# State-space mixer, routed experts, multi-head attention and quantised feed-forward layer

A Trainium2 kernel in raw Bass, and a series of changes to it. Each change is traced through the code, then its result is given.

The kernel runs five instruction streams, one per engine, over 1024 tokens in four stages: a state-space scan over 16 states, a two-choice expert layer, attention and a quantised feed-forward layer. `skewed` staggers the stages of a stream, so that in round r a stage with offset s handles item r - s with buffer (r - s) % 2. Attention covers 32 units of four heads: `turn_qk` and `copy_qk` transpose queries and keys into `qkt`, `mask_k` spreads the keys into zeroed `kmask` blocks, `row_scores` and `maxima` find row maxima, `shift` writes them into `qst`, and `key_scores`, `exps`, `weigh_v` and `norm_o` finish the softmax. Scores and sums pass through PSUM banks, and the operands lie in `weights` and, most of them double-buffered, in `work`. Counting semaphores order every exchange between engines.

## The inputs

The reference program's inputs, by name, type and shape:

~~~text
x: float32 [4, 256, 256]
ctx_1024: float32 [4, 256, 128]
fside_BxSx2_0: float32 [4, 256, 2]
L0_xattn_in_proj_w: float32 [256, 128]
L0_xattn_conv_w: float32 [256, 1, 4]
L0_xattn_conv_b: float32 [256]
L0_xattn_x_proj_w: float32 [40, 256]
L0_xattn_dt_proj_w: float32 [256, 8]
L0_xattn_dt_proj_b: float32 [256]
L0_xattn_A_log: float32 [256, 16]
L0_xattn_D: float32 [256]
L0_ffn_w_gate: float32 [8, 256]
L0_ffn_w1: float32 [8, 704, 256]
L0_ffn_w2: float32 [8, 256, 704]
L0_ffn_w3: float32 [8, 704, 256]
L1_xattn_Wq: float32 [256, 256]
L1_xattn_Wkv: float32 [128, 512]
L1_xattn_Wout: float32 [256, 256]
L1_xattn_bout: float32 [256]
L1_ffn_ln_w: float32 [256]
L1_ffn_ln_b: float32 [256]
L1_ffn_W1: float32 [1024, 256]
L1_ffn_b1: float32 [1024]
L1_ffn_W2: float32 [256, 1024]
L1_ffn_b2: float32 [256]
~~~

## The kernel

This version passes the check below. Parts that the changes do not touch are left out, as marked.

~~~python
from contextlib import ExitStack
from functools import partial
import numpy as np
import concourse.bass as bass
from concourse import mybir
P = 128
B, L, H = 4, 256, 256
T = B * L
NT = T // P
CTX = 128
DI, NST, DTR, TAPS = 256, 16, 8, 4
ND = DI // P
PADL = L + TAPS - 1
E, I = 8, 704
IC = I // 2
KI = (I + P - 1) // P
SLOT_TILES = (2 * T + E * (P - 1)) // P
NHEAD, HD = 32, 8
HPU = 4
UNITS = B * NHEAD // HPU
HS = 32
F = 4 * H
BLK = 32
LUTN = 129
EPS = 1e-5
MAGIC = 12582912.0
F32, BF16, F16 = mybir.dt.float32, mybir.dt.bfloat16, mybir.dt.float16
I32, U32 = mybir.dt.int32, mybir.dt.uint32
ALU = mybir.AluOpType
ACT = mybir.ActivationFunctionType
AX = mybir.AxisListType
LOG1P = (2.00000002, 0.6666624, 0.40026449, 0.27953006, 0.28165458)
def _columns(*sizes):
    at, out = 0, {}
    for name, n in sizes:
        out[name] = (at, at + n)
        at += n
    return out, at
MIX, MIX_N = _columns(("in_proj", DI), ("x_proj_bc", ND * 96), ("x_proj_dt", ND * DTR), ("conv_w", ND * TAPS),
                      ("conv_b", ND), ("dt_b", ND), ("skip", ND), ("a_log", ND * NST))
CON, CON_N = _columns(("ident", P), ("lut", LUTN), ("lut_key", LUTN), ("expert_order", NT * E),
                      ("tile_index", SLOT_TILES + 1), ("ones", E), ("freq", NT * 8), ("rope_sign", NT * 8))
LATE, LATE_N = _columns(("wq", 2 * H), ("wkv", 2 * H), ("wout", 2 * H), ("bout", H), ("ln_w", H), ("ln_b", H),
                        ("b1", F), ("b2", H))
ROUTE, ROUTE_N = _columns(("w_gate", 2 * E), ("pos", NT * 8))
def need(eng, sem, value):
    if not isinstance(value, int) or value > 0:
        eng.wait_ge(sem, value)
def skewed(eng, count, stages):
    late = max(s for s, _ in stages)
    first = late + late % 2 + 2
    loops = (count - first) // 2
    def peeled(r):
        for s, stage in stages:
            if 0 <= r - s < count:
                stage(r - s, (r - s) % 2)
    for r in range(first):
        peeled(r)
    with eng.Fori(0, loops) as v:
        for j in range(2):
            for s, stage in stages:
                stage(v * 2 + (first + j - s), (j - s) % 2)
    for r in range(first + 2 * loops, count + late):
        peeled(r)
def build(nc, x, ctx_t, mix, dt_proj, route, w13, w2, late, ffn_w1, ffn_w2, con, con16, bc_select, ident_b, out,
          upto=4):
    routed = nc.dram_tensor("routed_rows", (SLOT_TILES * P, H), F32, kind="Internal").ap()
    expert_out = nc.dram_tensor("expert_rows", (SLOT_TILES * P, H), F32, kind="Internal").ap()
    with ExitStack() as ctx:
        def sb(name, shape, dt=F32):
            return ctx.enter_context(nc.sbuf_tensor(name, shape, dt))
        def sem(name):
            return ctx.enter_context(nc.semaphore(name))
        ps = ctx.enter_context(nc.psum_tensor("ps", [P, 8, 512], F32))
# ... lines 75 to 100 left out
            def __init__(self, base, at=0):
                self.base, self.at = base, at
            def __call__(self, n, dt=F32):
                words = n if dt in (F32, I32, U32) else (n + 1) // 2
                got = self.base[:, self.at:self.at + words]
                self.at += words
                assert self.at <= self.base.shape[1], (self.at, self.base.shape)
                return got if dt == F32 else got.bitcast(dt)
        def col(table, tensor, name, a=0, b=None):
            lo, hi = table[name]
            return tensor[:, lo + a:(hi if b is None else lo + b)]
        ident = col(CON, cons, "ident")
        ident16, before16, ones16 = (cons16[:, i * P:(i + 1) * P] for i in range(3))
        EARLY = 5
# ... lines 115 to 126 left out
        dtl = c(T)
        c2 = Carve(weights, EARLY * W13E + 16 * P)
        c2.at = EARLY * W13E + 16 * P + T // 2 + 3 * ND * T
        xpad = c2(ND * B * PADL).rearrange("p (d b l) -> p d b l", d=ND, b=B)
        conv = c2(ND * T).rearrange("p (d t) -> p d t", d=ND)
        c3 = Carve(weights, EARLY * W13E + 16 * P + T // 2 + 3 * ND * T)
        sp_abs, sp_exp, sp_rec = (c3(ND * T) for _ in range(3))
        sp_relu = c3(ND * T)
        c3b = Carve(work, 3 * T)
        rem = c3b(T)
        sp_s, sp_s2 = sp_rec, sp_abs
        in_x, in_mix, in_misc, in_con, in_late, in_ffnw, out_done, zeroed = map(
            sem, ("in_x", "in_mix", "in_misc", "in_con", "in_late", "in_ffnw", "out_done", "zeroed"))
        in_w = sem("in_w")
        ln_stats, ln_mv, ln_sd, ln_out, ln_chain = map(sem, ("ln_stats", "ln_mv", "ln_sd", "ln_out", "ln_chain"))
        dve_step, act_step = sem("dve_step"), sem("act_step")
        zero_pad, proj_mm, proj_copied, conv_done, u_done = map(
            sem, ("zero_pad", "proj_mm", "proj_copied", "conv_done", "u_done"))
        xproj_mm, bc_top, dtl_copied, dt_mm, sp_parts, sp_sq, bc_split, dt_ready, a_ready = map(
            sem, ("xproj_mm", "bc_top", "dtl_copied", "dt_mm", "sp_parts", "sp_sq", "bc_split", "dt_ready", "a_ready"))
        b_mm, c_mm, c_copied, decay_done, drive_done, scan_done, prod_done, y_mm = map(
            sem, ("b_mm", "c_mm", "c_copied", "decay_done", "drive_done", "scan_done", "prod_done", "y_mm"))
        gate_done, gated, yt_mm, mixed = map(sem, ("gate_done", "gated", "yt_mm", "mixed"))
        xnt_mm, xnt_copied, logit_mm, picked, rank_mm, slots_ready, scattered = map(
            sem, ("xnt_mm", "xnt_copied", "logit_mm", "picked", "rank_mm", "slots_ready", "scattered"))
        wt_mm, wt_copied, wquant = map(sem, ("wt_mm", "wt_copied", "wquant"))
        row_in = [sem(f"row_in{i}") for i in range(2)]
        row_out = [sem(f"row_out{i}") for i in range(2)]
        row_mm, rowt_copied, up_mm, silu_done, h_done, ht_mm, ht_copied, down_mm, down_copied = map(
            sem, ("row_mm", "rowt_copied", "up_mm", "silu_done", "h_done", "ht_mm", "ht_copied", "down_mm",
                  "down_copied"))
        gathered = [sem(f"gathered{i}") for i in range(4)]
        combined = sem("combined")
        stack_zero, kv_mm, v_copied, roped, cast_hi, stacked, q_mm, rope_tab, sin_done = map(
            sem, ("stack_zero", "kv_mm", "v_copied", "roped", "cast_hi", "stacked", "q_mm", "rope_tab", "sin_done"))
        masked = sem("masked")
        t1_mm, t1_copied, mx_mm, mx_done, shift_done, t2_mm, t2_copied, s_mm, exp_done, v_unit = map(
            sem, ("t1_mm", "t1_copied", "mx_mm", "mx_done", "shift_done", "t2_mm", "t2_copied", "s_mm", "exp_done",
                  "v_unit"))
        pv_mm, o_copied, ot_mm, o_norm, at_mm, at_copied, wo_mm, attn_done = map(
            sem, ("pv_mm", "o_copied", "ot_mm", "o_norm", "at_mm", "at_copied", "wo_mm", "attn_done"))
        o_rec, shift_hi, fq_chain, f2_chain, hq_ready = map(
            sem, ("o_rec", "shift_hi", "fq_chain", "f2_chain", "hq_ready"))
        hq_mm, hq_copied, f1_mm, f1_done, gelu_done, fq_done, ft_mm, ft_copied, f2_mm, f2_done = map(
            sem, ("hq_mm", "hq_copied", "f1_mm", "f1_done", "gelu_done", "fq_done", "ft_mm", "ft_copied", "f2_mm",
                  "f2_done"))
        c = Carve(work)
        rt = [c(NT * E) for _ in range(12)]
        rt_lut = c(NT * LUTN)
        mask16 = c(NT * E, F16)
        small = [c(NT) for _ in range(6)]
        cum = c(4 * E)
# ... lines 179 to 183 left out
        fw_scr = [c(64) for _ in range(4)]
        c = Carve(work, xnt_at)
        xg = [c(H) for _ in range(2)]
        xgt = [c(2 * P) for _ in range(2)]
        silu_h = [c(I) for _ in range(2)]
        hbuf = [c(I) for _ in range(2)]
        c = Carve(work)
        ht = [c(KI * P).rearrange("p (j s) -> p j s", j=KI) for _ in range(2)]
        yrow = [c(H) for _ in range(2)]
        assert c.at <= xnt_at
        fw_raw = [weights[:, (EARLY + m) * W13E:(EARLY + m) * W13E + 2048] for m in range(2)]
        c = Carve(weights)
        gat = [[c(H) for _ in range(2)] for _ in range(4)]
        late_s = c(LATE_N)
        late_end = c.at
        qst = c(UNITS * 2 * P, F16).rearrange("p (u t r) -> p u t r", u=UNITS, t=2)
        kst = c(UNITS * 2 * P, F16).rearrange("p (u t r) -> p u t r", u=UNITS, t=2)
        vst = c(UNITS * 2 * P).rearrange("p (u t r) -> p u t r", u=UNITS, t=2)
        rope_a = c(NT * H)
        rope_b = c(NT * H)
        xnt3 = c(2 * T).rearrange("p (k t) -> p k t", k=2)
        cos8, sin8, ang = c(NT * 8), c(NT * 8), c(2 * NT * 8)
        ang2 = c(2 * NT * 8)
        c = Carve(work)
        qkt = [c(4 * P, F16) for _ in range(2)]
        q2t = [c(2 * P, F16) for _ in range(2)]
        kmask = [c(HPU * L, F16).rearrange("p (j k) -> p j k", j=HPU) for _ in range(2)]
        pexp = [c(HPU * 2 * L) for _ in range(2)]
        vu = [c(2 * P).rearrange("p (t r) -> p t r", t=2) for _ in range(2)]
        ost = [c(L) for _ in range(2)]
        mx = [c(2 * HPU) for _ in range(2)]
        nml = c(2 * HPU)
        orec = c(2 * HPU)
        attn = rope_b.rearrange("p (t u r) -> p t u r", t=2, u=UNITS)
        attnt = xnt3
        c = Carve(weights, late_end)
        xb = c(NT * H, BF16).rearrange("p (t h) -> p t h", t=NT)
        hn = c(NT * H)
# ... lines 222 to 232 left out
        r4 = [c(H, BF16) for _ in range(2)]
        bank16 = [ps[:, b, :].bitcast(F16) for b in range(8)]
        bankb = [ps[:, b, :].bitcast(BF16) for b in range(8)]
        block = ctx.enter_context(nc.Block())
        QN = 2
        @block.sync
        def _(sp):
            sp.dma_start(ctxt[:], ctx_t).then_inc(in_mix, 16)
            sp.dma_start(mixp[:], mix).then_inc(in_mix, 16)
            sp.dma_start(dtp[0:DTR, :], dt_proj).then_inc(in_mix, 16)
            sp.dma_start(xa[:], x.rearrange("(t p) h -> p t h", p=P)).then_inc(in_x, 16)
            sp.dma_start(sel, bc_select).then_inc(in_misc, 16)
            sp.dma_start(cons[:], con).then_inc(in_con, 16)
            sp.dma_start(cons16[:], con16).then_inc(in_con, 16)
            sp.dma_start(identb[:], ident_b).then_inc(in_con, 16)
            sp.dma_start(routep[:], route).then_inc(in_con, 16)
            if upto >= 2:
                for e in range(EARLY):
                    sp.dma_start(w13s[:, e].rearrange("p m k n -> p (m k n)"), w13[e]).then_inc(in_w, 16)
                sp.wait_ge(zero_pad, 3)
                sp.dma_start(routed.rearrange("(i p) h -> p i h", p=P),
                             zrow[:].unsqueeze(1).broadcast_to([P, SLOT_TILES, H])).then_inc(zeroed, 16)
                sp.wait_ge(mixed, B)
                for m, src in enumerate((ffn_w1, ffn_w2)):
                    sp.dma_start(fw_raw[m], src).then_inc(in_ffnw, 16)
                for e in range(E):
                    sp.dma_start(w2s[:, e].rearrange("p j n -> p (j n)"), w2[e]).then_inc(in_w, 16)
                for e in range(EARLY + 2, E):
                    sp.dma_start(w13s[:, e].rearrange("p m k n -> p (m k n)"), w13[e]).then_inc(in_w, 16)
                sp.wait_ge(wquant, QN)
                for e in range(EARLY, EARLY + 2):
                    sp.dma_start(w13s[:, e].rearrange("p m k n -> p (m k n)"), w13[e]).then_inc(in_w, 16)
                sp.wait_ge(scattered, 32 * NT)
                def load_rows(i, b):
                    need(sp, row_mm, i - 1)
                    sp.dma_start(xg[b], routed[bass.ds(i * P, P), :]).then_inc(row_in[b], 16)
                def store_rows(i, b):
                    sp.wait_ge(down_copied, i + 1)
                    sp.dma_start(expert_out[bass.ds(i * P, P), :], yrow[b]).then_inc(row_out[b], 16)
                skewed(sp, SLOT_TILES, [(0, load_rows), (3, store_rows)])
            if upto >= 3:
                sp.wait_ge(down_mm, SLOT_TILES)
                sp.dma_start(late_s, late).then_inc(in_late, 16)
            if upto < 4:
                sp.wait_ge([None, mixed, combined, attn_done][upto], [None, B, NT, NT][upto])
                sp.dma_start(out.rearrange("(t p) h -> p t h", p=P), xa[:]).then_inc(out_done, 16)
                sp.wait_ge(out_done, 16)
            else:
                with sp.Fori(0, NT) as t:
                    sp.wait_ge(f2_done, t + 1)
                    sp.dma_start(out[bass.ds(t * P, P), :], xa[:, bass.ds(t, 1), :].rearrange("p a h -> p (a h)")) \
                      .then_inc(out_done, 16)
                sp.wait_ge(out_done, 16 * NT)
        @block.gpsimd
        def _(pool):
            nc.gpsimd.memset(xpad[:, :, :, 0:TAPS - 1], 0.0).then_inc(zero_pad, 1)
            nc.gpsimd.memset(bcst, 0.0).then_inc(zero_pad, 1)
            nc.gpsimd.memset(zrow[:], 0.0).then_inc(zero_pad, 1)
            def times_c(n, b):
                pool.wait_ge(c_copied, n + 1)
                for d in range(ND):
                    pool.wait_ge(scan_done, n * ND + (d + 1))
                    nc.gpsimd.tensor_tensor(state[b][d], state[b][d], crow[b], ALU.mult).then_inc(prod_done, 1)
            skewed(pool, NST, [(0, times_c)])
            if upto < 2:
                return
            pool.wait_ge(zeroed, 16)
            pool.wait_ge(slots_ready, 1)
            pool.wait_ge(ln_out, 2 * NT)
            for t in range(NT):
                for s in range(2):
                    pool.indirect_dma_start(
                        routed, bass.IndirectOffsetOnAxis(ap=slots_i[:, s, t:t + 1].bitcast(U32), axis=0),
                        xn[:, t, :], None).then_inc(scattered, 16)
            for b in range(2):
                pool.wait_ge(row_out[b], 16 * ((SLOT_TILES + 1 - b) // 2))
            pool.wait_ge(down_mm, SLOT_TILES)
            for t in range(NT):
                need(pool, combined, t - 3)
                for s in range(2):
                    pool.indirect_dma_start(
                        gat[t % 4][s], None, expert_out,
                        bass.IndirectOffsetOnAxis(ap=slots_i[:, s, t:t + 1].bitcast(U32), axis=0),
                        ).then_inc(gathered[t % 4], 16)
            if upto < 3:
                return
            nc.gpsimd.memset(kst.rearrange("p u t r -> p (u t r)").bitcast(U32), 0).then_inc(stack_zero, 1)
            nc.gpsimd.memset(vst.rearrange("p u t r -> p (u t r)").bitcast(U32), 0).then_inc(stack_zero, 1)
            nc.gpsimd.memset(qst.rearrange("p u t r -> p (u t r)").bitcast(U32), 0).then_inc(stack_zero, 1)
            pool.wait_ge(stack_zero, 3)
            nc.gpsimd.memset(kst.rearrange("p u t (j r) -> p (u t j) r", r=HS)[:, :, 24:26], 1.0) \
              .then_inc(stack_zero, 1)
            nc.gpsimd.memset(vst.rearrange("p u t (j r) -> p (u t j) r", r=HS)[:, :, 8:9], 1.0) \
              .then_inc(stack_zero, 1)
            for b in range(2):
                nc.gpsimd.memset(kmask[b].rearrange("p j k -> p (j k)").bitcast(U32), 0).then_inc(stack_zero, 1)
            pool.wait_ge(v_copied, NT)
            pool.wait_ge(stack_zero, 7)
            def copy_v(n, b):
                pool.wait_ge(masked, HPU * min(n + 3, UNITS) if isinstance(n, int) else n * HPU + 3 * HPU)
                need(pool, pv_mm, n - 1)
                nc.gpsimd.tensor_copy(vu[b], vst[:, bass.ds(n, 1)].rearrange("p a t r -> p (a t) r")) \
                  .then_inc(v_unit, 1)
            def mask_k(n, b):
                need(pool, v_unit, n - 2)
                pool.wait_ge(t1_copied, n + 1)
                for j in range(HPU):
                    need(pool, masked, n * HPU + j)
                    need(pool, s_mm, HPU * (n - 2) + (j + 1) if not isinstance(n, int) or n >= 2 else 0)
                    r = slice(j * HS, (j + 1) * HS)
                    nc.gpsimd.tensor_copy(kmask[b][r, j, :].bitcast(U32), qkt[b][r, 2 * P:4 * P].bitcast(U32)) \
                      .then_inc(masked, 1)
            skewed(pool, UNITS, [(0, mask_k), (2, copy_v)])
        @block.tensor
        def _(pe):
            mm = nc.tensor.matmul
            pe.wait_ge(in_mix, 48)
            for d in range(ND):
                for h in range(2):
                    last = mm(ps[:, 2 * d + h, :], col(MIX, mixp, "in_proj", d * P, (d + 1) * P),
                              ctxt[:, h * 512:(h + 1) * 512], start=True, stop=True)
                last.then_inc(proj_mm, 1)
            for d in range(ND):
                pe.wait_ge(u_done, d + 1)
                for h in range(2):
                    uh = u[:, d, h * 512:(h + 1) * 512]
                    mm(ps[0:96, 4 + h, :], col(MIX, mixp, "x_proj_bc", d * 96, (d + 1) * 96), uh,
                       start=(d == 0), stop=(d == ND - 1))
                    last = mm(ps[0:DTR, 6 + h, :], col(MIX, mixp, "x_proj_dt", d * DTR, (d + 1) * DTR), uh,
                              start=(d == 0), stop=(d == ND - 1))
            last.then_inc(xproj_mm, 1)
            pe.wait_ge(dtl_copied, 1)
            for d in range(ND):
                for h in range(2):
                    last = mm(ps[:, 2 * d + h, :], dtp[0:DTR, d * P:(d + 1) * P], dtl[0:DTR, h * 512:(h + 1) * 512],
                              start=True, stop=True)
                last.then_inc(dt_mm, 1)
            pe.wait_ge(sp_parts, 2 * ND)
# ... lines 371 to 373 left out
            def spread(n, b):
                need(pe, drive_done, 2 * n)
                lhs = sel[:, bass.ds(n * P, P)]
                for h in range(2):
                    last = mm(ps[:, h, :], lhs, bcst[:, h * 512:(h + 1) * 512], start=True, stop=True)
                last.then_inc(b_mm, 1)
                need(pe, c_copied, n)
# ... lines 381 to 384 left out
            def add_y(n, b):
                for d in range(ND):
                    pe.wait_ge(prod_done, n * ND + (d + 1))
                    for h in range(2):
                        last = mm(ps[:, 4 + 2 * d + h, :], ident, state[b][d][:, h * 512:(h + 1) * 512],
                                  start=isinstance(n, int) and n == 0, stop=isinstance(n, int) and n == NST - 1)
                    last.then_inc(y_mm, 1)
# ... lines 392 to 440 left out
            def expert_of(i):
                return pe.value_load(tile_expert[0:1, bass.ds(i, 1)], min_val=0, max_val=E - 1)
            def turn_rows(i, b):
                pe.wait_ge(row_in[b], (i // 2) * 16 + 16 if isinstance(i, int) else (i - b) * 8 + 16)
                need(pe, rowt_copied, i)
                for k in range(2):
                    last = nc.tensor.transpose(ps[:, 6, k * P:(k + 1) * P], xg[b][:, k * P:(k + 1) * P], ident)
                last.then_inc(row_mm, 1)
# ... lines 449 to 468 left out
            def down(i, b):
# ... lines 470 to 472 left out
                for j in range(KI):
                    w = min(P, I - j * P)
                    last = mm(ps[:, 7, 0:H], ht[b][0:w, j, :],
                              w2s[0:w, bass.ds(e, 1), j, :].rearrange("p a n -> p (a n)"),
                              start=(j == 0), stop=(j == KI - 1))
                last.then_inc(down_mm, 1)
            skewed(pe, SLOT_TILES, [(2, turn_h), (0, turn_rows), (1, up), (2, down)])
            if upto < 3:
                return
            pe.wait_ge(in_late, 16)
            pe.wait_ge(down_copied, SLOT_TILES)
            for t in range(NT):
                last = mm(ps[:, t, :], ctxt[:, t * P:(t + 1) * P], col(LATE, late_s, "wkv"), start=True, stop=True)
                last.then_inc(kv_mm, 1)
            pe.wait_ge(roped, 1)
            transpose_normed(0, 3 * NT)
            pe.wait_ge(xnt_copied, 4)
            for t in range(NT):
                for k in range(2):
                    last = mm(ps[:, 4 + t // 2, (t % 2) * H:(t % 2 + 1) * H], xnt3[:, k, t * P:(t + 1) * P],
                              col(LATE, late_s, "wq", k * H, (k + 1) * H), start=(k == 0), stop=(k == 1))
            last.then_inc(q_mm, 1)
            pe.wait_ge(stacked, 2)
            pe.wait_ge(roped, 2)
            def turn_qk(n, b):
                need(pe, t2_copied, n - 1)
                need(pe, t1_copied, n)
                for a, st in enumerate((qst, kst)):
                    for t in range(2):
                        last = mm(ps[:, 6, (2 * a + t) * P:(2 * a + t + 1) * P],
                                  st[:, bass.ds(n, 1), t, :].rearrange("p a r -> p (a r)"), ident16,
                                  start=(a + t == 0), stop=(a + t == 3), skip_group_check=True)
                last.then_inc(t1_mm, 1)
            def row_scores(n, b, half):
                pe.wait_ge(t1_copied, n + 1)
                pe.wait_ge(masked, HPU * n + 2 * half + 2)
                need(pe, mx_done, 2 * n + half - 1)
                for t in range(2):
                    last = mm(ps[:, 2 * half + t, :], qkt[b][:, t * P:(t + 1) * P],
                              kmask[b][:, 2 * half:2 * half + 2, :].rearrange("p j k -> p (j k)"),
                              start=True, stop=True)
                last.then_inc(mx_mm, 1)
            def turn_q(n, b):
                pe.wait_ge(shift_done, n + 1)
                pe.wait_ge(t1_copied, n + 2 if not isinstance(n, int) else min(n + 2, UNITS))
                need(pe, t2_copied, n)
                for t in range(2):
                    last = mm(ps[:, 6, t * P:(t + 1) * P], qst[:, bass.ds(n, 1), t, :].rearrange("p a r -> p (a r)"),
                              ident16, start=(t == 0), stop=(t == 1), skip_group_check=True)
                last.then_inc(t2_mm, 1)
            def key_scores(n, b, half):
                pe.wait_ge(t2_copied, n + 1)
                for j in range(2 * half, 2 * half + 2):
                    need(pe, exp_done, HPU * n + (j - 1))
                    for t in range(2):
                        last = mm(ps[:, 4 + j % 2, t * L:(t + 1) * L], kmask[b][:, j, t * P:(t + 1) * P],
                                  q2t[b], start=(t == 0), stop=(t == 1), skip_group_check=True)
                    last.then_inc(s_mm, 1)
            def weigh_v(n, b):
                pe.wait_ge(exp_done, HPU * n + HPU)
                pe.wait_ge(v_unit, n + 1)
                need(pe, o_norm, n)
                for t in range(2):
                    for j in range(HPU):
                        last = mm(ps[j * HS:(j + 1) * HS, 7, 0:L], vu[b][:, t, j * HS:(j + 1) * HS],
                                  pexp[b][:, (j * 2 + t) * L:(j * 2 + t + 1) * L], start=(t == 0), stop=(t == 1),
                                  skip_group_check=True)
                last.then_inc(pv_mm, 1)
            def turn_o(n, b):
                pe.wait_ge(o_copied, n + 1)
                for t in range(2):
                    last = nc.tensor.transpose(ps[:, 7, L + t * P:L + (t + 1) * P], ost[b][:, t * P:(t + 1) * P],
                                               ident)
                last.then_inc(ot_mm, 1)
            skewed(pe, UNITS, [(2, turn_q), (1, partial(row_scores, half=0)), (4, turn_o),
                               (2, partial(key_scores, half=0)), (0, turn_qk), (1, partial(row_scores, half=1)),
                               (2, partial(key_scores, half=1)), (3, weigh_v)])
            pe.wait_ge(o_norm, UNITS)
            pe.wait_ge(mx_done, 2 * UNITS)
            for k in range(2):
                for t in range(NT):
                    last = nc.tensor.transpose(
                        ps[:, 2 * k + t // 4, (t % 4) * P:(t % 4 + 1) * P],
                        attn[:, t % 2, (t // 2) * 8 + 4 * k:(t // 2) * 8 + 4 * k + 4, :]
                        .rearrange("p u r -> p (u r)"), ident)
                last.then_inc(at_mm, 1)
            pe.wait_ge(at_copied, 2)
            for t in range(NT):
                for k in range(2):
                    last = mm(ps[:, 4 + t // 2, (t % 2) * H:(t % 2 + 1) * H], attnt[:, k, t * P:(t + 1) * P],
                              col(LATE, late_s, "wout", k * H, (k + 1) * H), start=(k == 0), stop=(k == 1))
            last.then_inc(wo_mm, 1)
# ... lines 565 to 573 left out
            def widen(t, b):
                need(pe, f1_done, t - 1)
                for h in range(2):
                    for k in range(2):
                        last = mm(ps[:, 2 * b + h, :], hqt[:, k, bass.ds(t * P, P)], w1q[:, k, h * 512:(h + 1) * 512],
                                  start=(k == 0), stop=(k == 1))
                last.then_inc(f1_mm, 1)
            def turn_f(t, b):
                pe.wait_ge(fq_done, t + 1)
                need(pe, ft_copied, t - 1)
                for j in range(F // P):
                    last = nc.tensor.transpose(bankb[4 + b][:, j * P:(j + 1) * P], gq[b][:, j * P:(j + 1) * P],
                                               identb[:])
                last.then_inc(ft_mm, 1)
            def narrow(t, b):
                pe.wait_ge(ft_copied, t + 1)
                need(pe, f2_done, t - 1)
                for j in range(F // P):
                    last = mm(ps[:, 6 + b, 0:H], gqt[b][:, j, :], w2q[:, j, :], start=(j == 0),
                              stop=(j == F // P - 1))
                last.then_inc(f2_mm, 1)
            skewed(pe, NT, [(0, widen), (1, turn_f), (2, narrow)])
        @block.scalar
        def _(act):
            A = nc.scalar.activation
            ln_round = [0]
            def deviation():
                ln_round[0] += 1
                act.wait_ge(ln_mv, NT * ln_round[0])
                A(sd[:], mv[:, :, 1], ACT.Sqrt, bias=eps_t).then_inc(ln_sd, 1)
# ... lines 604 to 634 left out
            def decays(n, b):
                for d in range(ND):
                    need(act, scan_done, ND * (n - 2) + (d + 1) if not isinstance(n, int) or n >= 2 else 0)
                    A(decay[b][d], dts[:, d, :], ACT.Exp, scale=acoef[:, bass.ds(n + d * NST, 1)]) \
                        .then_inc(decay_done, 1)
            def copy_c(n, b):
                act.wait_ge(c_mm, n + 1)
                need(act, prod_done, ND * (n - 1))
                A(crow[b], ps[:, 2:4, :], ACT.Copy).then_inc(c_copied, 1)
# ... lines 644 to 646 left out
            def copy_normed(dst, bank, seen):
                for k in range(2):
                    act.wait_ge(xnt_mm, seen + k + 1)
                    A(dst[:, k, :], ps[:, bank + 2 * k:bank + 2 * k + 2, :], ACT.Copy).then_inc(xnt_copied, 1)
# ... lines 651 to 662 left out
            def copy_rows(i, b):
                act.wait_ge(row_mm, i + 1)
                need(act, up_mm, 2 * i - 2)
                A(xgt[b], ps[:, 6, 0:2 * P], ACT.Copy).then_inc(rowt_copied, 1)
            def silus(i, b):
                act.wait_ge(up_mm, 2 * i + 1)
                need(act, h_done, i - 1)
                A(silu_h[b].rearrange("p (h n) -> p h n", h=2), ps[:, 0:2, 0:IC], ACT.Silu).then_inc(silu_done, 1)
            def copy_ht(i, b):
# ... lines 672 to 676 left out
                A(ht[b][0:I - 5 * P, 5, :], ps[0:I - 5 * P, 5, 2 * P:3 * P], ACT.Copy).then_inc(ht_copied, 1)
            skewed(act, SLOT_TILES, [(2, copy_ht), (0, copy_rows), (1, silus)])
            if upto < 3:
                return
            act.wait_ge(stack_zero, 5)
            for t in range(NT):
                act.wait_ge(kv_mm, t + 1)
                A(vst.rearrange("p (b g) t (j r) -> p b g t j r", b=B, r=HS)[:, t // 2, :, t % 2, :, 0:HD],
                  ps[:, t, H:2 * H].rearrange("p (g j r) -> p g j r", g=8, r=HD), ACT.Copy).then_inc(v_copied, 1)
            act.wait_ge(rope_tab, 1)
            A(ang, ang2, ACT.Sin).then_inc(sin_done, 1)
            def cast_stack(st, k):
                act.wait_ge(roped, k + 1)
                for t in range(NT):
                    dst = st.rearrange("p (b g) t (j r) -> p b g t j r", b=B, r=HS)[:, t // 2, :, t % 2]
                    src = rope_a[:, t * H:(t + 1) * H].rearrange("p (g j r) -> p g j r", g=8, r=HD)
                    second = 8 if k == 0 else 16
                    A(dst[:, :, :, 0:8], src, ACT.Copy).then_inc(cast_hi, 1)
                    A(dst[:, :, :, second:second + 8], src, ACT.Copy).then_inc(cast_hi, 1)
            cast_stack(kst, 0)
            deviation()
            copy_normed(xnt3, 0, 2)
            cast_stack(qst, 1)
            def copy_q2(n, b):
                act.wait_ge(t2_mm, n + 1)
                need(act, s_mm, HPU * (n - 1))
                A(q2t[b], ps[:, 6, 0:2 * P], ACT.Copy).then_inc(t2_copied, 1)
            def exps(n, b, half):
                need(act, pv_mm, n - 1)
                for j in range(2 * half, 2 * half + 2):
                    act.wait_ge(s_mm, HPU * n + (j + 1))
                    A(pexp[b][:, 2 * j * L:2 * (j + 1) * L], ps[:, 4 + j % 2, :], ACT.Exp,
                      scale=float(1.0 / np.sqrt(HD))).then_inc(exp_done, 1)
            def copy_qk(n, b):
                act.wait_ge(t1_mm, n + 1)
                need(act, mx_mm, 2 * (n - 1))
                need(act, masked, HPU * (n - 1))
                A(qkt[b], ps[:, 6, :], ACT.Copy).then_inc(t1_copied, 1)
            def copy_o(n, b):
                act.wait_ge(pv_mm, n + 1)
                need(act, ot_mm, n - 1)
                A(ost[b], ps[:, 7, 0:L], ACT.Copy).then_inc(o_copied, 1)
            skewed(act, UNITS, [(2, copy_q2), (4, copy_o), (2, partial(exps, half=0)), (0, copy_qk),
                                (2, partial(exps, half=1))])
            for k in range(2):
                act.wait_ge(at_mm, k + 1)
                A(attnt[:, k, :], ps[:, 2 * k:2 * k + 2, :], ACT.Copy).then_inc(at_copied, 1)
            if upto < 4:
                return
            deviation()
            deviation()
            for k in range(2):
                act.wait_ge(hq_mm, k + 1)
                A(hqt[:, k, :], bankb[k], ACT.Copy).then_inc(hq_copied, 1)
            def gelus(t, b):
                act.wait_ge(f1_done, t + 1)
                need(act, fq_done, t - 1)
                A(g1[b], f1[b], ACT.Gelu_apprx_tanh).then_inc(gelu_done, 1)
            def copy_f(t, b):
                act.wait_ge(ft_mm, t + 1)
                need(act, f2_mm, t - 1)
                A(gqt[b].rearrange("p k t -> p (k t)"), bankb[4 + b], ACT.Copy).then_inc(ft_copied, 1)
            skewed(act, NT, [(0, gelus), (1, copy_f)])
        @block.vector
        def _(dve):
            v = nc.vector
            chain = [0]
            def link(ins):
                chain[0] += 1
                ins.then_inc(ln_chain, 1)
                dve.wait_ge(ln_chain, chain[0])
# ... lines 748 to 790 left out
            for cf in LOG1P[3:0:-1]:
                link(v.scalar_tensor_tensor(out=dflat, in0=dflat, scalar=cf, in1=sp_s2, op0=ALU.add, op1=ALU.mult))
            link(v.scalar_tensor_tensor(out=dflat, in0=dflat, scalar=LOG1P[0], in1=sp_s, op0=ALU.add, op1=ALU.mult))
            link(v.tensor_tensor(dflat, dflat, sp_relu, ALU.add))
            link(v.tensor_tensor(dtu.rearrange("p d t -> p (d t)"), dflat, u.rearrange("p d t -> p (d t)"), ALU.mult))
            v.memset(dts.rearrange("p d (b l) -> p (d b) l", b=B)[:, :, 0:1], 1e25).then_inc(dt_ready, 1)
            def drives(n, b):
                dve.wait_ge(b_mm, n + 1)
                for d in range(ND):
                    if not isinstance(n, int) or n:
                        dve.wait_ge(scan_done, ND * (n - 1) + (d + 1))
                    v.tensor_tensor(drive[d], dtu[:, d, :], ps[:, 0:2, :].rearrange("p a n -> p (a n)"), ALU.mult) \
                        .then_inc(drive_done, 1)
            def scans(n, b):
                for d in range(ND):
                    need(dve, y_mm, ND * (n - 2) + (d + 1) if not isinstance(n, int) or n >= 2 else 0)
                    dve.wait_ge(drive_done, ND * n + (d + 1))
                    dve.wait_ge(decay_done, ND * n + (d + 1))
                    v.tensor_tensor_scan(state[b][d], decay[b][d], drive[d], 0.0, ALU.mult, ALU.add) \
                        .then_inc(scan_done, 1)
            skewed(dve, NST, [(0, drives), (0, scans)])
            dve.wait_ge(y_mm, ND * NST)
            dve.wait_ge(gate_done, 1)
# ... lines 814 to 831 left out
            def v3(a):
                return a.rearrange("p (t e) -> p t e", t=NT)
            def over(a):
                return a.unsqueeze(2).broadcast_to([P, NT, E])
# ... lines 836 to 876 left out
            link(v.tensor_reduce(te, tx, AX.X, ALU.add))
            v.tensor_scalar(tile_expert[:], te, float(E - 1), None, ALU.min).then_inc(slots_ready, 1)
            def mx_scales(scr, amax_in):
                am, e2, inv, sc = scr
# ... lines 881 to 887 left out
                def blocks(a):
                    return a.rearrange("p (n k) -> p n k", k=BLK)
# ... lines 890 to 896 left out
            for m in range(QN):
                dve.wait_ge(in_ffnw, 16 * (m + 1) if m else 32)
                if m:
                    dve.wait_ge(wt_mm, 2 * m)
# ... lines 901 to 909 left out
            def copy_down(i, b):
                dve.wait_ge(down_mm, i + 1)
                need(dve, row_out[b], (i // 2) * 16 if isinstance(i, int) else (i - b) * 8)
                v.tensor_copy(yrow[b], ps[:, 7, 0:H]).then_inc(down_copied, 1)
# ... lines 914 to 928 left out
            link(v.scalar_tensor_tensor(out=ang2, in0=ang2, scalar=float(-2 * np.pi), in1=ang, op0=ALU.mult,
                                        op1=ALU.add))
            v.tensor_scalar(ang2, ang2, 3.1415925, -3.1415925, ALU.min, ALU.max).then_inc(rope_tab, 1)
            dve.wait_ge(sin_done, 1)
            link(v.tensor_tensor(sin8, ang[:, 0:64], col(CON, cons, "rope_sign"), ALU.mult))
# ... lines 934 to 945 left out
            def low_halves(st, k):
                for t in range(NT):
                    dst = st.rearrange("p (b g) t (j r) -> p b g t j r", b=B, r=HS)[:, t // 2, :, t % 2]
                    src = rope_a[:, t * H:(t + 1) * H].rearrange("p (g j r) -> p g j r", g=8, r=HD)
                    dve.wait_ge(cast_hi, 2 * NT * k + 2 * t + 2)
                    low = 16 if k == 0 else 8
                    last = v.tensor_tensor(dst[:, :, :, low:low + 8], src, dst[:, :, :, 0:8], ALU.subtract)
                last.then_inc(stacked, 1)
# ... lines 954 to 963 left out
            low_halves(qst, 1)
            def norm_o(n, b):
                dve.wait_ge(ot_mm, n + 1)
                need(dve, o_norm, n)
                o = ps[:, 7, L:2 * L].rearrange("p (t j r) -> p t j r", t=2, r=HS)
                r = orec.rearrange("p (t j) -> p t j", t=2)
                v.reciprocal(r, o[:, :, :, HD]).then_inc(o_rec, 1)
                dve.wait_ge(o_rec, n + 1)
                v.tensor_tensor(attn[:, :, bass.ds(n, 1), :].rearrange("p t a (j r) -> p (t a) j r", r=HD), o[:, :, :, 0:HD],
                                r.unsqueeze(3).broadcast_to([P, 2, HPU, HD]), ALU.mult).then_inc(o_norm, 1)
            def maxima(n, b, half):
                dve.wait_ge(mx_mm, 2 * n + (half + 1))
                v.tensor_reduce(mx[b].rearrange("p (t h j) -> p h t j", t=2, h=2)[:, half],
                                ps[:, 2 * half:2 * half + 2, :].rearrange("p t (j k) -> p t j k", j=2),
                                AX.X, ALU.max).then_inc(mx_done, 1)
            def shift(n, b):
                dve.wait_ge(mx_done, 2 * n + 2)
                m3 = mx[b].rearrange("p (t j) -> p t j", t=2)
                dst = qst[:, bass.ds(n, 1)].rearrange("p a t (j r) -> p (a t) j r", r=HS)
                v.tensor_scalar(dst[:, :, :, 24], m3, -1.0, None, ALU.mult).then_inc(shift_hi, 1)
                dve.wait_ge(shift_hi, n + 1)
                v.scalar_tensor_tensor(out=dst[:, :, :, 25], in0=m3, scalar=-1.0, in1=dst[:, :, :, 24],
                                       op0=ALU.mult, op1=ALU.subtract).then_inc(shift_done, 1)
            skewed(dve, UNITS, [(1, partial(maxima, half=0)), (4, norm_o), (1, partial(maxima, half=1)), (1, shift)])
            dve.wait_ge(wo_mm, 1)
            for t in range(NT):
                link(v.tensor_tensor(xa[:, t, :], xa[:, t, :], ps[:, 4 + t // 2, (t % 2) * H:(t % 2 + 1) * H],
                                     ALU.add))
                v.tensor_tensor(xa[:, t, :], xa[:, t, :], col(LATE, late_s, "bout"), ALU.add).then_inc(attn_done, 1)
            if upto < 4:
                return
            dve.wait_ge(attn_done, NT)
            layer_norm(xa, xb)
# ... lines 997 to 1004 left out
            def add_b1(t, b):
                dve.wait_ge(f1_mm, t + 1)
                need(dve, gelu_done, t - 1)
                v.tensor_tensor(f1[b], ps[:, 2 * b:2 * b + 2, :].rearrange("p a n -> p (a n)"),
                                col(LATE, late_s, "b1"), ALU.add).then_inc(f1_done, 1)
            def quant_f(t, b):
                am, e2, inv, sc = fs[b]
                base = t * 7
                def linked(ins, k):
                    ins.then_inc(fq_chain, 1)
                    dve.wait_ge(fq_chain, base + k)
                def blocks(a):
                    return a.rearrange("p (n k) -> p n k", k=BLK)
                def wide(a):
                    return a.unsqueeze(2).broadcast_to([P, F // BLK, BLK])
# ... lines 1020 to 1029 left out
                v.scalar_tensor_tensor(out=blocks(gq[b]), in0=blocks(gy[b]), scalar=127.0, in1=wide(sc),
                                       op0=ALU.min, op1=ALU.mult).then_inc(fq_done, 1)
            def finish(t, b):
                dve.wait_ge(f2_mm, t + 1)
                def linked(ins, k):
                    ins.then_inc(f2_chain, 1)
                    dve.wait_ge(f2_chain, t * 2 + k)
                def tile(a):
                    return a[:, bass.ds(t, 1), :].rearrange("p a h -> p (a h)")
# ... lines 1039 to 1042 left out
def kernel(x, ctx_1024, fside_BxSx2_0, L0_xattn_in_proj_w, L0_xattn_conv_w, L0_xattn_conv_b, L0_xattn_x_proj_w,
# ... lines 1044 to 1049 left out
    def rows(a, n):
        a = np.asarray(a)
        return a.reshape(n, P, -1).transpose(1, 0, 2).reshape(P, -1)
    def every(a):
        return np.broadcast_to(np.asarray(a).reshape(1, -1), (P, np.asarray(a).size))
# ... lines 1055 to 1067 left out
    con = np.concatenate([eye, every(lut), every(key), every(np.tile(np.arange(E)[::-1], NT)),
                          every(np.arange(SLOT_TILES + 1)), np.ones((P, E)), every(np.tile(freq, NT)),
                          every(np.tile([-1.0, 1.0], NT * 4))], axis=1).astype(np.float32)
# ... lines 1071 to 1096 left out
    for name, a in given.items():
        arrays[f"in_{name}"] = np.ascontiguousarray(a)
        aps[name] = nc.dram_tensor(f"in_{name}", a.shape, mybir.dt.from_np(a.dtype), kind="ExternalInput").ap()
    aps["out"] = nc.dram_tensor("out_x", (T, H), F32, kind="ExternalOutput").ap()
# ... lines 1101 to 1104 left out
~~~

## The check

Each version is built for the chip and then run in the instruction-level simulator with its race detector on. The run must end, and the outputs must be finite and agree with the reference within bounds. A version can fail by a data race (a PSUM bank conflict among them), a semaphore race, a deadlock, NaN or inf, wrong values, a read of memory that it has not written, or a refusal by the build. The simulator fills memory that was never written with NaN and refuses most reads of bytes that still belong to an earlier tile.

## Change 1, to the kernel above

~~~diff
--- before.py
+++ after.py
@@ -973,12 +973,12 @@
                                 r.unsqueeze(3).broadcast_to([P, 2, HPU, HD]), ALU.mult).then_inc(o_norm, 1)
             def maxima(n, b, half):
                 dve.wait_ge(mx_mm, 2 * n + (half + 1))
-                v.tensor_reduce(mx[b].rearrange("p (t h j) -> p h t j", t=2, h=2)[:, half],
-                                ps[:, 2 * half:2 * half + 2, :].rearrange("p t (j k) -> p t j k", j=2),
+                v.tensor_reduce(mx[b][:, half * 4:half * 4 + 4],
+                                ps[:, 2 * half:2 * half + 2, :].rearrange("p j (t k) -> p (j t) k", t=2),
                                 AX.X, ALU.max).then_inc(mx_done, 1)
             def shift(n, b):
                 dve.wait_ge(mx_done, 2 * n + 2)
-                m3 = mx[b].rearrange("p (t j) -> p t j", t=2)
+                m3 = mx[b].rearrange("p (j t) -> p t j", t=2)
                 dst = qst[:, bass.ds(n, 1)].rearrange("p a t (j r) -> p (a t) j r", r=HS)
                 v.tensor_scalar(dst[:, :, :, 24], m3, -1.0, None, ALU.mult).then_inc(shift_hi, 1)
                 dve.wait_ge(shift_hi, n + 1)
~~~

The change makes `maxima` reduce each pair of score banks as head by query tile, store four adjacent columns of `mx[b]` per half, and makes `shift` read `mx[b]` in that order. Two things are to be checked: whether each bank and column half written by `row_scores` carries the head and tile under which `shift` reads it, and whether the shift written to `qst` keeps every `exps` result and sum usable.

`row_scores` multiplies query tile `t` by two `kmask` blocks into `ps[:, 2 * half + t, :]`, so a bank is a tile and its column halves are heads `2 * half` and `2 * half + 1`. The new `maxima` calls the bank `j` and the column half `t`, and `shift` reads `"p (j t) -> p t j"`. Two of the four pieces agree. The second head's tile 0 is read as the first head's tile 1, and the reverse. So the labels are exchanged, but all eight columns are written before `mx_done` reaches `2 * n + 2`.

`shift` stores one number per query and head, in columns 24 and 25 of `qst`; `kst` holds 1.0 there, so all 256 keys of a row move equally. The sum comes from the 1.0 in column 8 of `vst`, and `norm_o` multiplies by its reciprocal, so the common factor cancels. At scale 0.354, fp32 can fail only when the used and true maxima differ by more than about 230. A score is eight products, so such a gap needs the sixteen products of two scores to average more than 14; queries projected from normalised rows, with weights and keys of ordinary size, stay far inside that room. The outputs keep their values.

Verdict: it passes the check.

Result: the version passed the check.

## Change 2, on top of change 1

This one passes the check and is taken as given; a later change starts from it.

~~~diff
--- before.py
+++ after.py
@@ -159,7 +159,6 @@
         combined = sem("combined")
         stack_zero, kv_mm, v_copied, roped, cast_hi, stacked, q_mm, rope_tab, sin_done = map(
             sem, ("stack_zero", "kv_mm", "v_copied", "roped", "cast_hi", "stacked", "q_mm", "rope_tab", "sin_done"))
-        masked = sem("masked")
         t1_mm, t1_copied, mx_mm, mx_done, shift_done, t2_mm, t2_copied, s_mm, exp_done, v_unit = map(
             sem, ("t1_mm", "t1_copied", "mx_mm", "mx_done", "shift_done", "t2_mm", "t2_copied", "s_mm", "exp_done",
                   "v_unit"))
@@ -204,10 +203,8 @@
         xnt3 = c(2 * T).rearrange("p (k t) -> p k t", k=2)
         cos8, sin8, ang = c(NT * 8), c(NT * 8), c(2 * NT * 8)
         ang2 = c(2 * NT * 8)
-        c = Carve(work)
         qkt = [c(4 * P, F16) for _ in range(2)]
         q2t = [c(2 * P, F16) for _ in range(2)]
-        kmask = [c(HPU * L, F16).rearrange("p (j k) -> p j k", j=HPU) for _ in range(2)]
         pexp = [c(HPU * 2 * L) for _ in range(2)]
         vu = [c(2 * P).rearrange("p (t r) -> p t r", t=2) for _ in range(2)]
         ost = [c(L) for _ in range(2)]
@@ -324,25 +321,13 @@
               .then_inc(stack_zero, 1)
             nc.gpsimd.memset(vst.rearrange("p u t (j r) -> p (u t j) r", r=HS)[:, :, 8:9], 1.0) \
               .then_inc(stack_zero, 1)
-            for b in range(2):
-                nc.gpsimd.memset(kmask[b].rearrange("p j k -> p (j k)").bitcast(U32), 0).then_inc(stack_zero, 1)
             pool.wait_ge(v_copied, NT)
-            pool.wait_ge(stack_zero, 7)
+            pool.wait_ge(stack_zero, 5)
             def copy_v(n, b):
-                pool.wait_ge(masked, HPU * min(n + 3, UNITS) if isinstance(n, int) else n * HPU + 3 * HPU)
                 need(pool, pv_mm, n - 1)
                 nc.gpsimd.tensor_copy(vu[b], vst[:, bass.ds(n, 1)].rearrange("p a t r -> p (a t) r")) \
                   .then_inc(v_unit, 1)
-            def mask_k(n, b):
-                need(pool, v_unit, n - 2)
-                pool.wait_ge(t1_copied, n + 1)
-                for j in range(HPU):
-                    need(pool, masked, n * HPU + j)
-                    need(pool, s_mm, HPU * (n - 2) + (j + 1) if not isinstance(n, int) or n >= 2 else 0)
-                    r = slice(j * HS, (j + 1) * HS)
-                    nc.gpsimd.tensor_copy(kmask[b][r, j, :].bitcast(U32), qkt[b][r, 2 * P:4 * P].bitcast(U32)) \
-                      .then_inc(masked, 1)
-            skewed(pool, UNITS, [(0, mask_k), (2, copy_v)])
+            skewed(pool, UNITS, [(0, copy_v)])
         @block.tensor
         def _(pe):
             mm = nc.tensor.matmul
@@ -505,12 +490,12 @@
                 last.then_inc(t1_mm, 1)
             def row_scores(n, b, half):
                 pe.wait_ge(t1_copied, n + 1)
-                pe.wait_ge(masked, HPU * n + 2 * half + 2)
                 need(pe, mx_done, 2 * n + half - 1)
-                for t in range(2):
-                    last = mm(ps[:, 2 * half + t, :], qkt[b][:, t * P:(t + 1) * P],
-                              kmask[b][:, 2 * half:2 * half + 2, :].rearrange("p j k -> p (j k)"),
-                              start=True, stop=True)
+                for j in range(2 * half, 2 * half + 2):
+                    r = slice(j * HS, (j + 1) * HS)
+                    for t in range(2):
+                        last = mm(ps[:, j, t * L:(t + 1) * L], qkt[b][r, t * P:(t + 1) * P],
+                                  qkt[b][r, 2 * P:4 * P], start=(t == 0), stop=(t == 1), skip_group_check=True)
                 last.then_inc(mx_mm, 1)
             def turn_q(n, b):
                 pe.wait_ge(shift_done, n + 1)
@@ -524,9 +509,10 @@
                 pe.wait_ge(t2_copied, n + 1)
                 for j in range(2 * half, 2 * half + 2):
                     need(pe, exp_done, HPU * n + (j - 1))
+                    r = slice(j * HS, (j + 1) * HS)
                     for t in range(2):
-                        last = mm(ps[:, 4 + j % 2, t * L:(t + 1) * L], kmask[b][:, j, t * P:(t + 1) * P],
-                                  q2t[b], start=(t == 0), stop=(t == 1), skip_group_check=True)
+                        last = mm(ps[:, 4 + j % 2, t * L:(t + 1) * L], qkt[b][r, (2 + t) * P:(3 + t) * P],
+                                  q2t[b][r, :], start=(t == 0), stop=(t == 1), skip_group_check=True)
                     last.then_inc(s_mm, 1)
             def weigh_v(n, b):
                 pe.wait_ge(exp_done, HPU * n + HPU)
@@ -545,8 +531,8 @@
                                                ident)
                 last.then_inc(ot_mm, 1)
             skewed(pe, UNITS, [(2, turn_q), (1, partial(row_scores, half=0)), (4, turn_o),
-                               (2, partial(key_scores, half=0)), (0, turn_qk), (1, partial(row_scores, half=1)),
-                               (2, partial(key_scores, half=1)), (3, weigh_v)])
+                               (2, partial(key_scores, half=0)), (1, partial(row_scores, half=1)),
+                               (2, partial(key_scores, half=1)), (0, turn_qk), (3, weigh_v)])
             pe.wait_ge(o_norm, UNITS)
             pe.wait_ge(mx_done, 2 * UNITS)
             for k in range(2):
@@ -701,23 +687,21 @@
                 act.wait_ge(t2_mm, n + 1)
                 need(act, s_mm, HPU * (n - 1))
                 A(q2t[b], ps[:, 6, 0:2 * P], ACT.Copy).then_inc(t2_copied, 1)
-            def exps(n, b, half):
+            def exps(n, b):
                 need(act, pv_mm, n - 1)
-                for j in range(2 * half, 2 * half + 2):
+                for j in range(HPU):
                     act.wait_ge(s_mm, HPU * n + (j + 1))
                     A(pexp[b][:, 2 * j * L:2 * (j + 1) * L], ps[:, 4 + j % 2, :], ACT.Exp,
                       scale=float(1.0 / np.sqrt(HD))).then_inc(exp_done, 1)
             def copy_qk(n, b):
                 act.wait_ge(t1_mm, n + 1)
-                need(act, mx_mm, 2 * (n - 1))
-                need(act, masked, HPU * (n - 1))
+                need(act, s_mm, HPU * (n - 1))
                 A(qkt[b], ps[:, 6, :], ACT.Copy).then_inc(t1_copied, 1)
             def copy_o(n, b):
                 act.wait_ge(pv_mm, n + 1)
                 need(act, ot_mm, n - 1)
                 A(ost[b], ps[:, 7, 0:L], ACT.Copy).then_inc(o_copied, 1)
-            skewed(act, UNITS, [(2, copy_q2), (4, copy_o), (2, partial(exps, half=0)), (0, copy_qk),
-                                (2, partial(exps, half=1))])
+            skewed(act, UNITS, [(2, copy_q2), (4, copy_o), (2, exps), (0, copy_qk)])
             for k in range(2):
                 act.wait_ge(at_mm, k + 1)
                 A(attnt[:, k, :], ps[:, 2 * k:2 * k + 2, :], ACT.Copy).then_inc(at_copied, 1)
~~~

## Change 3, to the kernel above

~~~diff
--- before.py
+++ after.py
@@ -159,7 +159,7 @@
         combined = sem("combined")
         stack_zero, kv_mm, v_copied, roped, cast_hi, stacked, q_mm, rope_tab, sin_done = map(
             sem, ("stack_zero", "kv_mm", "v_copied", "roped", "cast_hi", "stacked", "q_mm", "rope_tab", "sin_done"))
-        masked = sem("masked")
+        masked01, masked23 = sem("masked01"), sem("masked23")
         t1_mm, t1_copied, mx_mm, mx_done, shift_done, t2_mm, t2_copied, s_mm, exp_done, v_unit = map(
             sem, ("t1_mm", "t1_copied", "mx_mm", "mx_done", "shift_done", "t2_mm", "t2_copied", "s_mm", "exp_done",
                   "v_unit"))
@@ -329,19 +329,19 @@
             pool.wait_ge(v_copied, NT)
             pool.wait_ge(stack_zero, 7)
             def copy_v(n, b):
-                pool.wait_ge(masked, HPU * min(n + 3, UNITS) if isinstance(n, int) else n * HPU + 3 * HPU)
+                pool.wait_ge(masked01, 2 * min(n + 3, UNITS) if isinstance(n, int) else n * 2 + 6)
                 need(pool, pv_mm, n - 1)
                 nc.gpsimd.tensor_copy(vu[b], vst[:, bass.ds(n, 1)].rearrange("p a t r -> p (a t) r")) \
                   .then_inc(v_unit, 1)
             def mask_k(n, b):
                 need(pool, v_unit, n - 2)
                 pool.wait_ge(t1_copied, n + 1)
-                for j in range(HPU):
-                    need(pool, masked, n * HPU + j)
+                for j in range(2):
+                    need(pool, masked01, n * 2 + j)
                     need(pool, s_mm, HPU * (n - 2) + (j + 1) if not isinstance(n, int) or n >= 2 else 0)
                     r = slice(j * HS, (j + 1) * HS)
                     nc.gpsimd.tensor_copy(kmask[b][r, j, :].bitcast(U32), qkt[b][r, 2 * P:4 * P].bitcast(U32)) \
-                      .then_inc(masked, 1)
+                      .then_inc(masked01, 1)
             skewed(pool, UNITS, [(0, mask_k), (2, copy_v)])
         @block.tensor
         def _(pe):
@@ -505,7 +505,7 @@
                 last.then_inc(t1_mm, 1)
             def row_scores(n, b, half):
                 pe.wait_ge(t1_copied, n + 1)
-                pe.wait_ge(masked, HPU * n + 2 * half + 2)
+                pe.wait_ge([masked01, masked23][half], 2 * n + 2)
                 need(pe, mx_done, 2 * n + half - 1)
                 for t in range(2):
                     last = mm(ps[:, 2 * half + t, :], qkt[b][:, t * P:(t + 1) * P],
@@ -545,7 +545,7 @@
                                                ident)
                 last.then_inc(ot_mm, 1)
             skewed(pe, UNITS, [(2, turn_q), (1, partial(row_scores, half=0)), (4, turn_o),
-                               (2, partial(key_scores, half=0)), (0, turn_qk), (1, partial(row_scores, half=1)),
+                               (0, turn_qk), (2, partial(key_scores, half=0)), (1, partial(row_scores, half=1)),
                                (2, partial(key_scores, half=1)), (3, weigh_v)])
             pe.wait_ge(o_norm, UNITS)
             pe.wait_ge(mx_done, 2 * UNITS)
@@ -701,23 +701,24 @@
                 act.wait_ge(t2_mm, n + 1)
                 need(act, s_mm, HPU * (n - 1))
                 A(q2t[b], ps[:, 6, 0:2 * P], ACT.Copy).then_inc(t2_copied, 1)
-            def exps(n, b, half):
+            def exps(n, b, heads):
                 need(act, pv_mm, n - 1)
-                for j in range(2 * half, 2 * half + 2):
+                for j in heads:
                     act.wait_ge(s_mm, HPU * n + (j + 1))
                     A(pexp[b][:, 2 * j * L:2 * (j + 1) * L], ps[:, 4 + j % 2, :], ACT.Exp,
                       scale=float(1.0 / np.sqrt(HD))).then_inc(exp_done, 1)
             def copy_qk(n, b):
                 act.wait_ge(t1_mm, n + 1)
                 need(act, mx_mm, 2 * (n - 1))
-                need(act, masked, HPU * (n - 1))
+                need(act, masked01, 2 * (n - 1))
+                need(act, masked23, 2 * (n - 1))
                 A(qkt[b], ps[:, 6, :], ACT.Copy).then_inc(t1_copied, 1)
             def copy_o(n, b):
                 act.wait_ge(pv_mm, n + 1)
                 need(act, ot_mm, n - 1)
                 A(ost[b], ps[:, 7, 0:L], ACT.Copy).then_inc(o_copied, 1)
-            skewed(act, UNITS, [(2, copy_q2), (4, copy_o), (2, partial(exps, half=0)), (0, copy_qk),
-                                (2, partial(exps, half=1))])
+            skewed(act, UNITS, [(2, copy_q2), (4, copy_o), (2, partial(exps, heads=[0])), (0, copy_qk),
+                                (2, partial(exps, heads=[1, 2, 3]))])
             for k in range(2):
                 act.wait_ge(at_mm, k + 1)
                 A(attnt[:, k, :], ps[:, 2 * k:2 * k + 2, :], ACT.Copy).then_inc(at_copied, 1)
@@ -984,7 +985,15 @@
                 dve.wait_ge(shift_hi, n + 1)
                 v.scalar_tensor_tensor(out=dst[:, :, :, 25], in0=m3, scalar=-1.0, in1=dst[:, :, :, 24],
                                        op0=ALU.mult, op1=ALU.subtract).then_inc(shift_done, 1)
-            skewed(dve, UNITS, [(1, partial(maxima, half=0)), (4, norm_o), (1, partial(maxima, half=1)), (1, shift)])
+            def mask_k(n, b):
+                dve.wait_ge(t1_copied, n + 1)
+                for j in range(2, HPU):
+                    need(dve, s_mm, HPU * (n - 2) + (j + 1) if not isinstance(n, int) or n >= 2 else 0)
+                    r = slice(j * HS, (j + 1) * HS)
+                    v.tensor_copy(kmask[b][r, j, :], qkt[b][r, 2 * P:4 * P]).then_inc(masked23, 1)
+            dve.wait_ge(stack_zero, 7)
+            skewed(dve, UNITS, [(1, partial(maxima, half=0)), (4, norm_o), (1, partial(maxima, half=1)), (1, shift),
+                                (0, mask_k)])
             dve.wait_ge(wo_mm, 1)
             for t in range(NT):
                 link(v.tensor_tensor(xa[:, t, :], xa[:, t, :], ps[:, 4 + t // 2, (t % 2) * H:(t % 2 + 1) * H],
~~~

The change gives heads 2 and 3 of the `kmask` copy to the vector engine, splits `masked` into `masked01` and `masked23`, moves `turn_qk` earlier, and splits `exps` after head 0. Two things are to be checked: whether the new stage orders on all four engines leave no circle of waits, and whether every write and read of `kmask` and `qkt` is ordered by the two semaphores.

In round r, `turn_qk(r)` needs `t2_copied` at r - 1, from `copy_q2(r-2)` at the head of the scalar round, and `t1_copied` at r, from the round before. It now precedes `key_scores(r-2)`, so `copy_qk(r)` gets `t1_mm` without it. With n = r - 2, head 2 waits for `exp_done` 4n + 1, issued ahead of `copy_qk`; head 3 waits for 4n + 2, issued behind it. The vector `mask_k(r)`, last in its round, needs `t1_copied` r + 1 and `s_mm` up to 4(r - 1), while `row_scores(r-1)` asks only for `masked23` 2r. The gpsimd copy needs `s_mm` 4n + 1 and 4n + 2. No wait leads back to itself.

Both writers of `kmask` first wait for `stack_zero` 7. `row_scores` waits for `masked01` or `masked23` at 2n + 2, and `key_scores` follows it. Each rewrite waits for that head's `s_mm` count two units back; matmuls complete in program order (the Trainium skill, "TensorE: Matmul & The Clock Gate"), so both readers are done. `copy_qk` waits for `mx_mm` and both semaphores at 2(n - 1), covering every reader of `qkt[b]`.

Verdict: it passes the check.

Result: the version passed the check.

## Change 4, on top of change 3

~~~diff
--- before.py
+++ after.py
@@ -991,7 +991,6 @@
                     need(dve, s_mm, HPU * (n - 2) + (j + 1) if not isinstance(n, int) or n >= 2 else 0)
                     r = slice(j * HS, (j + 1) * HS)
                     v.tensor_copy(kmask[b][r, j, :], qkt[b][r, 2 * P:4 * P]).then_inc(masked23, 1)
-            dve.wait_ge(stack_zero, 7)
             skewed(dve, UNITS, [(1, partial(maxima, half=0)), (4, norm_o), (1, partial(maxima, half=1)), (1, shift),
                                 (0, mask_k)])
             dve.wait_ge(wo_mm, 1)
~~~

The change removes the vector engine's wait for `stack_zero` to reach 7 ahead of its attention loop. Two things are to be checked: whether another wait orders the zeroing of both `kmask` buffers before the first vector `mask_k` writes to them, and whether `row_scores` and `key_scores` find zeros in every `kmask` block that neither `mask_k` fills.

Three zeroing memsets and two of 1.0 bring `stack_zero` to 5; the memset of `kmask[0]` is the sixth count and that of `kmask[1]` the seventh. In round 0 the vector engine runs only `mask_k(0)`, which waits for `t1_copied` 1. `copy_qk(0)` gives that count after `t1_mm` 1, as its other thresholds are negative. `turn_qk(0)` stands behind `pe.wait_ge(stacked, 2)`, `low_halves` behind `cast_hi`, and the scalar casts behind `act.wait_ge(stack_zero, 5)`. This chain proves five memsets, not the sixth. The vector copy of head 2 into `kmask[0]` is therefore unordered against the memset of the same bytes: a data race. A memset that lands second clears the keys.

The unfilled blocks are read first by `row_scores(0)`, half 0, after `masked01` 2. The gpsimd `mask_k` gives that count behind `pool.wait_ge(stack_zero, 7)`, and half 1 and `key_scores` follow on the tensor engine, so the zeros are there. Unit 1 of the vector copy is also safe, because `maxima(0)` ahead of it waits for `mx_mm` 1. The race in unit 0 remains.

Verdict: it fails with a data race.

Result: the version failed with a data race.

~~~text
RaceCondition: Single-core race (core 0)
WRITE(work) without proper synchronization with prior op WRITE(work) which is Pool instruction #78, but this WRITE is only synchronized with Pool instructions through #77.
Prior Instruction I-351 :  PL Memset out=[dt.uint32@work_set+768:[[8000, 128], [1, 512]]] mode=Const constant=0  update:S[stack_zero]++1
Current Instruction I-3772 : DVE TensorCopy wait:S[t1_copied]>=1 out=[dt.float16@work_set+1026048:[[16000, 32], [1, 256]]] in=[dt.float16@work_set+1024256:[[16000, 32], [1, 256]]]  update:S[masked23]++1
~~~

## Change 5, to the kernel above

~~~diff
--- before.py
+++ after.py
@@ -524,9 +524,10 @@
                 pe.wait_ge(t2_copied, n + 1)
                 for j in range(2 * half, 2 * half + 2):
                     need(pe, exp_done, HPU * n + (j - 1))
+                    r = slice(j * HS, (j + 1) * HS)
                     for t in range(2):
-                        last = mm(ps[:, 4 + j % 2, t * L:(t + 1) * L], kmask[b][:, j, t * P:(t + 1) * P],
-                                  q2t[b], start=(t == 0), stop=(t == 1), skip_group_check=True)
+                        last = mm(ps[:, 4 + j % 2, t * L:(t + 1) * L], qkt[b][r, (2 + t) * P:(3 + t) * P],
+                                  q2t[b][r, :], start=(t == 0), stop=(t == 1), skip_group_check=True)
                     last.then_inc(s_mm, 1)
             def weigh_v(n, b):
                 pe.wait_ge(exp_done, HPU * n + HPU)
~~~

The change makes `key_scores` multiply a head's 32-partition slices of `qkt` and `q2t` instead of a full-height `kmask` block and all of `q2t`. Two things are to be checked: whether `copy_qk` leaves `qkt[b]` untouched until both halves of `key_scores` for the unit two earlier have read it, and whether the sliced products equal the masked ones for every head.

`copy_qk(r)` writes the buffer that unit r - 2 used, since the parity is the same. It waits for `t1_mm` r + 1, `mx_mm` 2(r - 1) and `masked` 4(r - 1). On the tensor engine the order in a round is `key_scores` half 0, `turn_qk`, `row_scores` half 1, `key_scores` half 1. So `t1_mm` r + 1 covers half 0 only, and the other two counts cover `row_scores` and `mask_k`. Half 1 now reads `qkt[b]` for heads 2 and 3, and none of these counts includes it.

At round 2, head 2 of unit 0 waits for `exp_done` 1, which the first half of `exps` supplies ahead of `copy_qk(2)`. `row_scores(1)` has waited for `t1_copied` 2, not 3. The read of unit 0 and the write of unit 2 thus have no order between them: a data race, and a late read takes unit 2's keys.

In `kmask[b][:, j, :]` only the 32 partitions of head `j` are nonzero, and they copy `qkt[b][r, 2 * P:4 * P]`. Columns `(2 + t) * P:(3 + t) * P` are the same keys, so the sliced product equals the masked one. The race alone decides.

Verdict: it fails with a data race.

Result: the version failed with a data race.

~~~text
RaceCondition: Single-core race (core 0)
READ(work) without proper synchronization with prior op WRITE(work) which is Activation instruction #238, but this READ is only synchronized with Activation instructions through #236.
Prior Instruction I-2891 : ACT Activation wait:S[masked]>=4 out=[dt.float16@work_set:[[16000, 128], [1, 512]]] in=[dt.float32@ps_set+3072:[[4096, 128], [1, 512]], 0, 1, 0] func=ActivationFunctionType.Copy  update:S[t1_copied]++1
Current Instruction I-1850 :  PE Matmult wait:S[exp_done]>=1 out=[dt.float32@ps_set+2048:[[4096, 128], [1, 256]]] in=[dt.float16@work_set+1025024:[[16000, 32], [1, 256]], dt.float16@work_set+1024256:[[16000, 32], [1, 128]]] start_tensor_calc=True stop_tensor_calc=False tile_size=(32, 128) tile_position=(64, 0) 
~~~

## Change 6, on top of change 2

~~~diff
--- before.py
+++ after.py
@@ -957,8 +957,8 @@
                                 r.unsqueeze(3).broadcast_to([P, 2, HPU, HD]), ALU.mult).then_inc(o_norm, 1)
             def maxima(n, b, half):
                 dve.wait_ge(mx_mm, 2 * n + (half + 1))
-                v.tensor_reduce(mx[b][:, half * 4:half * 4 + 4],
-                                ps[:, 2 * half:2 * half + 2, :].rearrange("p j (t k) -> p (j t) k", t=2),
+                v.tensor_reduce(mx[b].rearrange("p (t h j) -> p h t j", t=2, h=2)[:, half],
+                                ps[:, 2 * half:2 * half + 2, :].rearrange("p t (j k) -> p t j k", j=2),
                                 AX.X, ALU.max).then_inc(mx_done, 1)
             def shift(n, b):
                 dve.wait_ge(mx_done, 2 * n + 2)
~~~

The change makes `maxima` read each pair of score banks as query tile by head and store strided columns of `mx[b]`, leaving `row_scores` and `shift` alone. Two things are to be checked: whether each maximum lands in the column from which `shift` takes it for the same head and tile, and whether the shift in `qst` keeps every `exps` result and row sum within usable range.

In the version it starts from, `row_scores` writes `ps[:, j, t * L:(t + 1) * L]`, so a bank is a head and a column half is a query tile. The new `maxima` calls the bank `t` and the column half `j`, and stores to column 4 * bank + 2 * `half` + column half. `shift` reads `"p (j t) -> p t j"`, that is, column 2 * head + tile. Heads 0 and 3 land in columns 0, 1 and 6, 7, as read. Head 1 lands in 4 and 5, which are read as head 2, and head 2 lands in 2 and 3, read as head 1. The tile is always right; heads 1 and 2 are exchanged. All eight columns are written before `mx_done` reaches `2 * n + 2`.

The number in `qst` columns 24 and 25 meets 1.0 in `kst` for all 256 keys, so a row's exponentials share one factor. The sum, from the 1.0 in column 8 of `vst`, carries it too, and `norm_o` cancels it. At scale 0.354, fp32 can fail only when the two heads' maxima differ by more than about 230, that is, when the sixteen products behind two scores average more than 14. Queries projected from normalised rows, with weights and keys of ordinary size, stay far below that, so every result and sum stays usable.

Verdict: it passes the check.

Result: the version passed the check.

## Change 7, on top of change 3

~~~diff
--- before.py
+++ after.py
@@ -524,9 +524,10 @@
                 pe.wait_ge(t2_copied, n + 1)
                 for j in range(2 * half, 2 * half + 2):
                     need(pe, exp_done, HPU * n + (j - 1))
+                    r = slice(j * HS, (j + 1) * HS)
                     for t in range(2):
-                        last = mm(ps[:, 4 + j % 2, t * L:(t + 1) * L], kmask[b][:, j, t * P:(t + 1) * P],
-                                  q2t[b], start=(t == 0), stop=(t == 1), skip_group_check=True)
+                        last = mm(ps[:, 4 + j % 2, t * L:(t + 1) * L], qkt[b][r, (2 + t) * P:(3 + t) * P],
+                                  q2t[b][r, :], start=(t == 0), stop=(t == 1), skip_group_check=True)
                     last.then_inc(s_mm, 1)
             def weigh_v(n, b):
                 pe.wait_ge(exp_done, HPU * n + HPU)
@@ -545,8 +546,8 @@
                                                ident)
                 last.then_inc(ot_mm, 1)
             skewed(pe, UNITS, [(2, turn_q), (1, partial(row_scores, half=0)), (4, turn_o),
-                               (0, turn_qk), (2, partial(key_scores, half=0)), (1, partial(row_scores, half=1)),
-                               (2, partial(key_scores, half=1)), (3, weigh_v)])
+                               (2, partial(key_scores, half=0)), (1, partial(row_scores, half=1)),
+                               (2, partial(key_scores, half=1)), (0, turn_qk), (3, weigh_v)])
             pe.wait_ge(o_norm, UNITS)
             pe.wait_ge(mx_done, 2 * UNITS)
             for k in range(2):
~~~

The change makes `key_scores` multiply 32-partition slices of `qkt` and `q2t` instead of `kmask` blocks, and moves `turn_qk` behind both halves of `key_scores`. Two things are to be checked: whether every `exp_done` count that `key_scores` awaits can be reached before `copy_qk` needs that round's `turn_qk`, and whether `copy_qk` overwrites `qkt[b]` only after `key_scores` has finished with it.

In round 2 the scalar engine issues `copy_q2(0)`, `exps` for head 0, `copy_qk(2)`, then `exps` for heads 1, 2 and 3. The tensor engine now issues both halves of `key_scores(0)` ahead of `turn_qk(2)`. Heads 0 and 1 wait for no `exp_done` count, as their thresholds are not positive, and head 2 waits for 1, which the exponential of head 0 gives. Head 3 waits for 2, which the exponential of head 1 must give.

That exponential stands behind `copy_qk(2)`, which waits for `t1_mm` 3. Units 0 and 1 have given 2; the third count comes from `turn_qk(2)`, behind head 3 on the tensor engine. So head 3 waits for the exponential, the exponential for `copy_qk(2)`, that copy for `turn_qk(2)`, and `turn_qk(2)` for head 3. The circle is closed, and both `mask_k` stages park on `t1_copied` 3.

The overwrite of `qkt[b]` is itself ordered: matmuls complete in program order (the Trainium skill, "TensorE: Matmul & The Clock Gate"), so `t1_mm` r + 1 would follow both halves of `key_scores(r-2)`. The deadlock comes before that protection matters.

Verdict: it deadlocks.

Result: the version deadlocked.

~~~text
DeadlockException: Deadlock detected!
simulate(): machine quiescent with 9 timeline(s) still parked — deadlock:
  Core 0: ACT waits for PE, PE waits for ACT.
  The program has branches, so an instruction said to be still to come may never run.
  Core 0: ACT is stuck at I-2840 (EventSemaphore, just before kernel.py:716): t1_mm (Sem181) is 2 and must be >= 3. PE I-1810 (Matmult, kernel.py:502) would add 1, but comes 6 instructions after I-1803, where PE is stuck; 5 more instructions would add to it.
  Core 0: PE is stuck at I-1803 (Matmult, kernel.py:529): exp_done (Sem189) is 1 and must be >= 2. ACT I-2844 (Activation, kernel.py:709) would add 1, but comes 3 instructions after I-2840, where ACT is stuck; 30 more instructions would add to it.
[cut]
~~~
